# The Pool engine's accumulation of expert outputs: a one-partition scratch tile and a small copy ahead of each accumulating DMA

A Trainium2 kernel in raw Bass, reviewed for correctness before it was run.

## The reference

~~~python
import numpy as np
import jax
import jax.numpy as jnp
def _softmax(x, axis=-1):
    return jax.nn.softmax(x, axis=axis)
def _gelu(x):
    return jax.nn.gelu(x, approximate=True)
def _silu(x):
    return jax.nn.silu(x)
def _sigmoid(x):
    return jax.nn.sigmoid(x)
def _layernorm(x, axis=-1, eps=1e-05):
    m = jnp.mean(x, axis=axis, keepdims=True)
    v = jnp.var(x, axis=axis, keepdims=True)
    return (x - m) / jnp.sqrt(v + eps)
def _scatter_add(tgt, idx, src, axis=0):
    return tgt.at[idx].add(src)
def _segment_sum(src, seg, n):
    return jax.ops.segment_sum(src, seg, n)
kernel_name = 'mk_flamingo_gated_d2_seqx_r4_0b75fa'
def setup_inputs(seed: int=0):
    np.random.seed(seed)
    _w = jnp.asarray
    def _rec_inputs():
        import jax
        import jax.numpy as jnp
        _rk = jax.random.key(seed)
        x = 7.22e-05 + 1 * jax.random.normal(jax.random.fold_in(_rk, 1), (2, 1024, 256), jnp.float32)
        _lenS = 1024 - jax.random.randint(jax.random.fold_in(_rk, 7), (2,), 0, max(1, 1024 // 4) + 1, jnp.int32)
        _lenS2 = 77 - jax.random.randint(jax.random.fold_in(_rk, 8), (2,), 0, max(1, 77 // 4) + 1, jnp.int32)
        _ctx_1024P = jax.random.normal(jax.random.fold_in(_rk, 11), (2, 16, 256), jnp.float32)
        _ctx_1024c = jax.random.dirichlet(jax.random.fold_in(_rk, 511), 0.3 * jnp.ones((16,), jnp.float32), (2, 77))
        _ctx_1024t = jnp.einsum('bsk,bkd->bsd', _ctx_1024c, _ctx_1024P)
        _ctx_1024t = _ctx_1024t * jax.lax.rsqrt(jnp.mean(jnp.square(_ctx_1024t)) + 1e-12) * 0.953939
        ctx_1024 = 4.13588e-05 + 0.999923 * (_ctx_1024t + 0.3 * jax.random.normal(jax.random.fold_in(_rk, 611), (2, 77, 256), jnp.float32))
        _validS = jnp.arange(1024)[None, :] < _lenS[:, None]
        _validS2 = jnp.arange(77)[None, :] < _lenS2[:, None]
        _causal = jnp.tril(jnp.ones((1024, 1024), dtype=bool))
        mask_BxSxS2_bk1 = jnp.broadcast_to(_validS2[:, None, :], (2, 1024, 77))
        mask_BxS2_bk1 = jnp.broadcast_to(_validS2[:, :], (2, 77))
        _g = jax.random.normal(jax.random.fold_in(_rk, 9001), (2, 2), jnp.float32)
        _g = jnp.sign(_g) * jnp.maximum(jnp.abs(_g), 1.0) + (_g == 0) * 1.0
        g_xattn = _g[0]
        g_ffn = _g[1]
        return (x, ctx_1024, mask_BxSxS2_bk1, mask_BxS2_bk1, g_xattn, g_ffn)
    x, ctx_1024, mask_BxSxS2_bk1, mask_BxS2_bk1, g_xattn, g_ffn = _rec_inputs()
    def _L0_xattn_setup():
        import jax, jax.numpy as jnp
        import numpy as np
        HIDDEN = 256
        NUM_HEADS = 16
        DK = 64
        DV = 64
        NEG_INF = -1000000000.0
        key = jax.random.key(seed)
        ks = jax.random.split(key, 12)
        B, S = (4, 512)
        scale = 0.02
        return {'q_hidden_inputs': jax.random.normal(ks[0], (B, S, HIDDEN), dtype=jnp.float32), 'k_hidden_inputs': jax.random.normal(ks[1], (B, S, HIDDEN), dtype=jnp.float32), 'v_hidden_inputs': jax.random.normal(ks[2], (B, S, HIDDEN), dtype=jnp.float32), 'mask': jax.random.randint(ks[3], (B, S, S), 0, 2) > 0, 'wq': jax.random.normal(ks[4], (NUM_HEADS, HIDDEN, DK), dtype=jnp.float32) * scale, 'bq': jax.random.normal(ks[5], (NUM_HEADS, DK), dtype=jnp.float32) * scale, 'wk': jax.random.normal(ks[6], (NUM_HEADS, HIDDEN, DK), dtype=jnp.float32) * scale, 'bk': jax.random.normal(ks[7], (NUM_HEADS, DK), dtype=jnp.float32) * scale, 'wv': jax.random.normal(ks[8], (NUM_HEADS, HIDDEN, DV), dtype=jnp.float32) * scale, 'bv': jax.random.normal(ks[9], (NUM_HEADS, DV), dtype=jnp.float32) * scale, 'wo': jax.random.normal(ks[10], (NUM_HEADS * DV, HIDDEN), dtype=jnp.float32) * scale, 'bo': jax.random.normal(ks[11], (HIDDEN,), dtype=jnp.float32) * scale}
    _L0_xattn_all = _L0_xattn_setup()
    _L0_xattn_in = {k: v for k, v in _L0_xattn_all.items() if k in ('wq', 'bq', 'wk', 'bk', 'wv', 'bv', 'wo', 'bo')}
    del _L0_xattn_all
    def _L0_ffn_setup():
        import jax, jax.numpy as jnp
        import numpy as np
        B, S, DIM = (4, 1024, 256)
        BASE_COUPLING = 0.1
        NUM_CYCLES = 3
        def _gelu(x):
            return jax.nn.gelu(x, approximate=False)
        def _coupling_net(h, w1, b1, w2, b2, w3, b3, w4, b4):
            h = _gelu(h @ w1 + b1)
            h = _gelu(h @ w2 + b2)
            h = _gelu(h @ w3 + b3)
            return jax.nn.sigmoid(h @ w4 + b4)
        def _global_net(h, w1, b1, w2, b2, w3, b3):
            h = _gelu(h @ w1 + b1)
            h = _gelu(h @ w2 + b2)
            return jax.nn.sigmoid(h @ w3 + b3)
        def _twist(x):
            o_r, o_i, p_r, p_i = jnp.split(x, 4, axis=-1)
            return jnp.concatenate([p_r, -p_i, -o_r, o_i], axis=-1)
        key = jax.random.key(seed)
        ks = jax.random.split(key, 9)
        d = DIM
        def w(k, fan_in, fan_out):
            return jax.random.normal(k, (fan_in, fan_out), dtype=jnp.float32) / np.sqrt(fan_in).astype(np.float32)
        inp = {'x': jax.random.normal(ks[0], (B, S, d), dtype=jnp.float32)}
        cn_dims = [(d, d), (d, d // 2), (d // 2, d // 4), (d // 4, 1)]
        for i, (a, b) in enumerate(cn_dims):
            inp[f'cn_w{i + 1}'] = w(ks[1 + i], a, b)
            inp[f'cn_b{i + 1}'] = jnp.zeros((b,), dtype=jnp.float32)
        gc_dims = [(d, d // 2), (d // 2, d // 4), (d // 4, 1)]
        for i, (a, b) in enumerate(gc_dims):
            inp[f'gc_w{i + 1}'] = w(ks[5 + i], a, b)
            inp[f'gc_b{i + 1}'] = jnp.zeros((b,), dtype=jnp.float32)
        inp['adaptive_range'] = jnp.full((1,), 0.2, dtype=jnp.float32)
        return inp
    _L0_ffn_all = _L0_ffn_setup()
    _L0_ffn_in = {k: v for k, v in _L0_ffn_all.items() if k in ('cn_w1', 'cn_b1', 'cn_w2', 'cn_b2', 'cn_w3', 'cn_b3', 'cn_w4', 'cn_b4', 'gc_w1', 'gc_b1', 'gc_w2', 'gc_b2', 'gc_w3', 'gc_b3', 'adaptive_range')}
    del _L0_ffn_all
    def _L1_xattn_setup():
        import jax, jax.numpy as jnp
        import numpy as np
        B, S, T, D, H = (4, 512, 512, 256, 16)
        HD = D // H
        key = jax.random.key(seed)
        ks = jax.random.split(key, 7)
        src = jax.random.normal(ks[0], (B, S, D), dtype=jnp.float32)
        tgt = jax.random.normal(ks[1], (B, T, D), dtype=jnp.float32)
        attention_mask = jax.random.bernoulli(ks[2], 0.9, (B, S))
        scale = 1.0 / np.sqrt(D)
        Wq = jax.random.normal(ks[3], (D, D), dtype=jnp.float32) * scale
        Wk = jax.random.normal(ks[4], (D, D), dtype=jnp.float32) * scale
        Wv = jax.random.normal(ks[5], (D, D), dtype=jnp.float32) * scale
        Wo = jax.random.normal(ks[6], (D, D), dtype=jnp.float32) * scale
        return {'src': src, 'tgt': tgt, 'attention_mask': attention_mask, 'Wq': Wq, 'Wk': Wk, 'Wv': Wv, 'Wo': Wo}
    _L1_xattn_all = _L1_xattn_setup()
    _L1_xattn_in = {k: v for k, v in _L1_xattn_all.items() if k in ('Wq', 'Wk', 'Wv', 'Wo')}
    del _L1_xattn_all
    def _L1_ffn_setup():
        import jax, jax.numpy as jnp
        import numpy as np
        D_MODEL = 256
        NUM_EXPERTS = 8
        HIDDEN = 512
        TOP_K = 2
        SHARED_HIDDEN = 512
        BATCH, SEQ = (4, 512)
        key = jax.random.key(seed)
        ks = jax.random.split(key, 8)
        s = 1.0 / np.sqrt(D_MODEL)
        sh = 1.0 / np.sqrt(HIDDEN)
        return {'x': jax.random.normal(ks[0], (BATCH, SEQ, D_MODEL), dtype=jnp.float32), 'w_router': jax.random.normal(ks[1], (D_MODEL, NUM_EXPERTS), dtype=jnp.float32) * s, 'w1': jax.random.normal(ks[2], (NUM_EXPERTS, D_MODEL, HIDDEN), dtype=jnp.float32) * s, 'w3': jax.random.normal(ks[3], (NUM_EXPERTS, D_MODEL, HIDDEN), dtype=jnp.float32) * s, 'w2': jax.random.normal(ks[4], (NUM_EXPERTS, HIDDEN, D_MODEL), dtype=jnp.float32) * sh, 'ws1': jax.random.normal(ks[5], (D_MODEL, SHARED_HIDDEN), dtype=jnp.float32) * s, 'ws3': jax.random.normal(ks[6], (D_MODEL, SHARED_HIDDEN), dtype=jnp.float32) * s, 'ws2': jax.random.normal(ks[7], (SHARED_HIDDEN, D_MODEL), dtype=jnp.float32) * sh}
    _L1_ffn_all = _L1_ffn_setup()
    _L1_ffn_in = {k: v for k, v in _L1_ffn_all.items() if k in ('w_router', 'w1', 'w3', 'w2', 'ws1', 'ws3', 'ws2')}
    del _L1_ffn_all
    return {'x': x, 'ctx_1024': ctx_1024, 'mask_BxSxS2_bk1': mask_BxSxS2_bk1, 'mask_BxS2_bk1': mask_BxS2_bk1, 'g_xattn': g_xattn, 'g_ffn': g_ffn, 'L0_xattn_wq': _L0_xattn_in['wq'], 'L0_xattn_bq': _L0_xattn_in['bq'], 'L0_xattn_wk': _L0_xattn_in['wk'], 'L0_xattn_bk': _L0_xattn_in['bk'], 'L0_xattn_wv': _L0_xattn_in['wv'], 'L0_xattn_bv': _L0_xattn_in['bv'], 'L0_xattn_wo': _L0_xattn_in['wo'], 'L0_xattn_bo': _L0_xattn_in['bo'], 'L0_ffn_cn_w1': _L0_ffn_in['cn_w1'], 'L0_ffn_cn_b1': _L0_ffn_in['cn_b1'], 'L0_ffn_cn_w2': _L0_ffn_in['cn_w2'], 'L0_ffn_cn_b2': _L0_ffn_in['cn_b2'], 'L0_ffn_cn_w3': _L0_ffn_in['cn_w3'], 'L0_ffn_cn_b3': _L0_ffn_in['cn_b3'], 'L0_ffn_cn_w4': _L0_ffn_in['cn_w4'], 'L0_ffn_cn_b4': _L0_ffn_in['cn_b4'], 'L0_ffn_gc_w1': _L0_ffn_in['gc_w1'], 'L0_ffn_gc_b1': _L0_ffn_in['gc_b1'], 'L0_ffn_gc_w2': _L0_ffn_in['gc_w2'], 'L0_ffn_gc_b2': _L0_ffn_in['gc_b2'], 'L0_ffn_gc_w3': _L0_ffn_in['gc_w3'], 'L0_ffn_gc_b3': _L0_ffn_in['gc_b3'], 'L0_ffn_adaptive_range': _L0_ffn_in['adaptive_range'], 'L1_xattn_Wq': _L1_xattn_in['Wq'], 'L1_xattn_Wk': _L1_xattn_in['Wk'], 'L1_xattn_Wv': _L1_xattn_in['Wv'], 'L1_xattn_Wo': _L1_xattn_in['Wo'], 'L1_ffn_w_router': _L1_ffn_in['w_router'], 'L1_ffn_w1': _L1_ffn_in['w1'], 'L1_ffn_w3': _L1_ffn_in['w3'], 'L1_ffn_w2': _L1_ffn_in['w2'], 'L1_ffn_ws1': _L1_ffn_in['ws1'], 'L1_ffn_ws3': _L1_ffn_in['ws3'], 'L1_ffn_ws2': _L1_ffn_in['ws2']}
def reference(x, ctx_1024, mask_BxSxS2_bk1, mask_BxS2_bk1, g_xattn, g_ffn, L0_xattn_wq, L0_xattn_bq, L0_xattn_wk, L0_xattn_bk, L0_xattn_wv, L0_xattn_bv, L0_xattn_wo, L0_xattn_bo, L0_ffn_cn_w1, L0_ffn_cn_b1, L0_ffn_cn_w2, L0_ffn_cn_b2, L0_ffn_cn_w3, L0_ffn_cn_b3, L0_ffn_cn_w4, L0_ffn_cn_b4, L0_ffn_gc_w1, L0_ffn_gc_b1, L0_ffn_gc_w2, L0_ffn_gc_b2, L0_ffn_gc_w3, L0_ffn_gc_b3, L0_ffn_adaptive_range, L1_xattn_Wq, L1_xattn_Wk, L1_xattn_Wv, L1_xattn_Wo, L1_ffn_w_router, L1_ffn_w1, L1_ffn_w3, L1_ffn_w2, L1_ffn_ws1, L1_ffn_ws3, L1_ffn_ws2):
    import jax
    import jax.numpy as jnp
    def _L0_xattn_ref(q_hidden_inputs, k_hidden_inputs, v_hidden_inputs, mask, wq, bq, wk, bk, wv, bv, wo, bo):
        import jax, jax.numpy as jnp
        import numpy as np
        HIDDEN = 256
        NUM_HEADS = 16
        DK = 64
        DV = 64
        NEG_INF = -1000000000.0
        q = jnp.einsum('bsd,hdk->bhsk', q_hidden_inputs, wq) + bq[None, :, None, :]
        k = jnp.einsum('bsd,hdk->bhsk', k_hidden_inputs, wk) + bk[None, :, None, :]
        v = jnp.einsum('bsd,hdv->bhsv', v_hidden_inputs, wv) + bv[None, :, None, :]
        scores = jnp.einsum('bhsk,bhtk->bhst', q, k) / jnp.sqrt(jnp.float32(DK))
        scores = jnp.where(mask[:, None, :, :], scores, NEG_INF)
        attn = jax.nn.softmax(scores, axis=-1)
        out = jnp.einsum('bhst,bhtv->bhsv', attn, v)
        B, H, Sq, Dv = out.shape
        out = jnp.transpose(out, (0, 2, 1, 3)).reshape(B, Sq, H * Dv)
        return out @ wo + bo
    def _L0_ffn_ref(x, cn_w1, cn_b1, cn_w2, cn_b2, cn_w3, cn_b3, cn_w4, cn_b4, gc_w1, gc_b1, gc_w2, gc_b2, gc_w3, gc_b3, adaptive_range):
        import jax, jax.numpy as jnp
        import numpy as np
        B, S, DIM = (4, 1024, 256)
        BASE_COUPLING = 0.1
        NUM_CYCLES = 3
        def _gelu(x):
            return jax.nn.gelu(x, approximate=False)
        def _coupling_net(h, w1, b1, w2, b2, w3, b3, w4, b4):
            h = _gelu(h @ w1 + b1)
            h = _gelu(h @ w2 + b2)
            h = _gelu(h @ w3 + b3)
            return jax.nn.sigmoid(h @ w4 + b4)
        def _global_net(h, w1, b1, w2, b2, w3, b3):
            h = _gelu(h @ w1 + b1)
            h = _gelu(h @ w2 + b2)
            return jax.nn.sigmoid(h @ w3 + b3)
        def _twist(x):
            o_r, o_i, p_r, p_i = jnp.split(x, 4, axis=-1)
            return jnp.concatenate([p_r, -p_i, -o_r, o_i], axis=-1)
        global_context = x.mean(axis=1, keepdims=True)
        gf = _global_net(global_context, gc_w1, gc_b1, gc_w2, gc_b2, gc_w3, gc_b3)
        out = x
        for _ in range(NUM_CYCLES):
            tf = _coupling_net(out, cn_w1, cn_b1, cn_w2, cn_b2, cn_w3, cn_b3, cn_w4, cn_b4)
            combined = 0.7 * gf + 0.3 * tf
            coupling = BASE_COUPLING + adaptive_range * (combined - 0.5) * 2.0
            out = out + coupling * _twist(out)
        return out
    def _L1_xattn_ref(src, tgt, attention_mask, Wq, Wk, Wv, Wo):
        import jax, jax.numpy as jnp
        import numpy as np
        B, S, T, D, H = (4, 512, 512, 256, 16)
        HD = D // H
        b, s, d = src.shape
        t = tgt.shape[1]
        q = (tgt @ Wq.T).reshape(b, t, H, HD).transpose(0, 2, 1, 3)
        k = (src @ Wk.T).reshape(b, s, H, HD).transpose(0, 2, 1, 3)
        v = (src @ Wv.T).reshape(b, s, H, HD).transpose(0, 2, 1, 3)
        scores = jnp.einsum('bhtd,bhsd->bhts', q, k) / np.sqrt(HD)
        mask = attention_mask[:, None, None, :]
        scores = jnp.where(mask, scores, -jnp.inf)
        attn = jax.nn.softmax(scores, axis=-1)
        out = jnp.einsum('bhts,bhsd->bhtd', attn, v)
        out = out.transpose(0, 2, 1, 3).reshape(b, t, d)
        return out @ Wo.T
    def _L1_ffn_ref(x, w_router, w1, w3, w2, ws1, ws3, ws2):
        import jax, jax.numpy as jnp
        import numpy as np
        D_MODEL = 256
        NUM_EXPERTS = 8
        HIDDEN = 512
        TOP_K = 2
        SHARED_HIDDEN = 512
        BATCH, SEQ = (4, 512)
        orig_shape = x.shape
        xf = x.reshape(-1, D_MODEL)
        T = xf.shape[0]
        logits = xf @ w_router
        scores = jax.nn.softmax(logits, axis=-1)
        expert_weights, expert_indices = jax.lax.top_k(scores, TOP_K)
        cw = jnp.zeros((T, NUM_EXPERTS), dtype=xf.dtype)
        cw = cw.at[jnp.arange(T)[:, None], expert_indices].add(expert_weights)
        h = jax.nn.silu(jnp.einsum('td,edh->teh', xf, w1)) * jnp.einsum('td,edh->teh', xf, w3)
        y = jnp.einsum('teh,ehd->ted', h, w2)
        moe_out = jnp.einsum('te,ted->td', cw, y)
        shared = jax.nn.silu(xf @ ws1) * (xf @ ws3) @ ws2
        out = shared / (TOP_K + 1) + moe_out * (TOP_K / (TOP_K + 1))
        return out.reshape(orig_shape)
    x = x + jnp.tanh(g_xattn[0]) * _L0_xattn_ref(_layernorm(x, axis=-1), ctx_1024, ctx_1024, mask_BxSxS2_bk1, L0_xattn_wq, L0_xattn_bq, L0_xattn_wk, L0_xattn_bk, L0_xattn_wv, L0_xattn_bv, L0_xattn_wo, L0_xattn_bo)
    x = x + jnp.tanh(g_ffn[0]) * _L0_ffn_ref(_layernorm(x, axis=-1), L0_ffn_cn_w1, L0_ffn_cn_b1, L0_ffn_cn_w2, L0_ffn_cn_b2, L0_ffn_cn_w3, L0_ffn_cn_b3, L0_ffn_cn_w4, L0_ffn_cn_b4, L0_ffn_gc_w1, L0_ffn_gc_b1, L0_ffn_gc_w2, L0_ffn_gc_b2, L0_ffn_gc_w3, L0_ffn_gc_b3, L0_ffn_adaptive_range)
    x = x + jnp.tanh(g_xattn[1]) * _L1_xattn_ref(ctx_1024, _layernorm(x, axis=-1), mask_BxS2_bk1, L1_xattn_Wq, L1_xattn_Wk, L1_xattn_Wv, L1_xattn_Wo)
    x = x + jnp.tanh(g_ffn[1]) * _L1_ffn_ref(_layernorm(x, axis=-1), L1_ffn_w_router, L1_ffn_w1, L1_ffn_w3, L1_ffn_w2, L1_ffn_ws1, L1_ffn_ws3, L1_ffn_ws2)
    return x
_drawn_inputs = setup_inputs
def setup_inputs(seed=0):
    import zlib
    import numpy as np
    out = dict(_drawn_inputs(seed))
    spreads = {'g_ffn': (-1.0, 0.554),
     'L0_ffn_cn_b1': (0.0, 0.8),
     'L0_ffn_cn_b2': (0.0, 2.0),
     'L0_ffn_cn_b3': (0.0, 0.713),
     'L0_ffn_gc_b1': (0.0, 0.785),
     'L0_ffn_gc_b2': (0.0, 0.47)}
    factors = {'L0_xattn_wq': 8.0,
     'L0_xattn_bq': 23.801,
     'L0_xattn_wk': 8.0,
     'L0_xattn_bk': 64.0,
     'L0_xattn_bv': 4.321,
     'L0_xattn_bo': 3.376,
     'L0_ffn_gc_w1': 5.345,
     'L0_ffn_gc_w2': 4.46}
    for name, (base, spread) in spreads.items():
        noise = np.random.default_rng([zlib.crc32(name.encode()), seed]).standard_normal(out[name].shape)
        drawn = base * np.exp(spread * noise) if base else spread * noise
        out[name] = jnp.asarray(drawn.astype(out[name].dtype))
    for name, factor in factors.items():
        out[name] = (out[name] * factor).astype(out[name].dtype)
    return out
~~~

## The kernel before

This version passed the check below.

Parts that the change does not touch are left out, as marked.

~~~python
from contextlib import ExitStack
import concourse.bass as bass
from concourse import mybir
P = 128
B, S, D = 2, 1024, 256
T = B * S // P
TB = T // B
KD = D // P
NK = 77
H = 16
DK = 64
HD = D // H
PAIRS = H // 2
PW = 2 * NK
HK = H * NK
HALF = HK // 2
KC = (HK + P - 1) // P
LASTK = HK - (KC - 1) * P
BO_ROW = 96
UNITS = [(0, 6), (6, 12), (12, 16)]
PTG = [(0, 4), (4, 8), (8, KC)]
ZS = PW + P
ZN = PAIRS * ZS + P
ZL = 104
Z1 = ZL + HALF + 48
G4 = 512
NG = B * S // G4
NE = 8
F = 512
FC = F // P
GROUPS = [0, 8, 4, 12]
SLOTS = 2 * B * S // P + NE - 1
RW = D + 2
EPS = 1e-5
BIG = 1e30
F32 = mybir.dt.float32
BF16 = mybir.dt.bfloat16
I32 = mybir.dt.int32
U32 = mybir.dt.uint32
ALU = mybir.AluOpType
ACT = mybir.ActivationFunctionType
AX = mybir.AxisListType
C_ID = 0
C_UP = C_ID + P
C_BD = C_UP + P
C_IN = C_BD + 8
C_RE = C_IN + KC * 3
C_TH = C_RE + NE
C_SL = C_TH + T
C_SG = C_SL + SLOTS
C_TK = C_SG + 1
C_SP = C_TK + T
C_N = C_SP + 1
V_GX, V_GF, V_AR, V_GB3, V_CB4 = 0, 2, 4, 5, 6
V_CB1, V_CB2, V_CB3, V_GB1, V_GB2 = 7, 9, 10, 11, 12
V_BK, V_BV, V_BQ = 13, 21, 29
V_N = 37
def heads_of(c):
    last = min(c * P + P, HK) - 1
    return c * P // NK, last // NK - c * P // NK + 1
class Chain:
    def __init__(self, eng, sem):
        self.eng, self.sem, self.base, self.n = eng, sem, 0, 0
    def __call__(self, ins):
        ins.then_inc(self.sem, 1)
        self.n += 1
        self.eng.wait_ge(self.sem, self.base + self.n)
    def mark(self, ins):
        ins.then_inc(self.sem, 1)
        self.n += 1
    def sync(self):
        self.eng.wait_ge(self.sem, self.base + self.n)
    def enter(self, turn, each):
        self.at = self.n + (self.base if isinstance(self.base, int) else 0)
        self.base, self.n, self.each = self.at + turn * each, 0, each
    def leave(self, turns):
        assert self.n == self.each, (self.n, self.each)
        self.base, self.n = self.at + turns * self.each, 0
def after(eng, sem, value):
    if not isinstance(value, int) or value > 0:
        eng.wait_ge(sem, value)
def halves_of(c):
    h0, n = heads_of(c)
    return sorted({h0 // 8, (h0 + n - 1) // 8})
def spread(ap, axis, shape):
    return ap.unsqueeze(axis).to_broadcast(shape)
def build(nc, x, ctxT, maskT, mask1, consts, small, wk0, wv0, wq0T, wo0, bo0, cw1, cw2, cw3, cw4,
          gw1, gw2, gw3, wq1, wk1, wv1, wo1, wr, w1, w3, w2, ws1, ws3, ws2, out, dbg=None):
    st = ExitStack()
    with st:
        def sb(name, cols, dt=F32, rows=P):
            return st.enter_context(nc.sbuf_tensor(name, [rows] + (cols if isinstance(cols, list) else [cols]), dt))
        def sem(name):
            return st.enter_context(nc.semaphore(name))
        ps = st.enter_context(nc.psum_tensor("ps", [P, 8, 512], F32))
        xs = sb("x_rows", [T, D])
        con = sb("consts_sb", C_N)
        par = sb("params_sb", V_N)
        ctx = sb("ctx_sb", [KD, B * NK])
        early = sb("early", 2 * NE * KD * F)
        middle = sb("middle", NE * FC * D + T * RW)
        work = sb("work", 7424)
        late = sb("late", 7168)
        mrow_u8 = sb("mask_row_u8", [B, NK], mybir.dt.uint8, 1)
        mrf = sb("mask_row_f", [B, NK], rows=1); mval = sb("mask_valid", [4], rows=1)
        masks = sb("masks", 4 * HK // 2 + B * S // 2 + B * S // 4)
        stats = sb("stats", [T, 6]); mv = sb("mean_var", [T, 2])
        vare = sb("var_eps", T); rstd = sb("rstd", T); mhalf = sb("minus_half", T)
        mx = sb("maxes", H); den = sb("den", H); rden = sb("rden", H)
        gate = sb("gates", 4); gw = sb("gate_work", 8)
        ones_bf = sb("ones_bf", P, BF16)
        up_bf = sb("upper_bf", P, BF16)
        csum = sb("feature_sums", [KD, NG])
        gcx = sb("gc_x", [KD, B]); gh1 = sb("gc_h1", B); gh2 = sb("gc_h2", B, rows=64); gtan = sb("gc_tanh", B)
        cpl = sb("coupling", 4); hb = sb("half_biases", 2)
        def cut(region, at, shape):
            n = 1
            for s in shape:
                n *= s
            v = region[:, at:at + n]
            if len(shape) == 1:
                return v
            names = "abcd"[:len(shape)]
            return v.rearrange(f"p ({' '.join(names)}) -> p {' '.join(names)}", **dict(zip(names[1:], shape[1:])))
        ident = con[:, C_ID:C_ID + P]
        wk_s = cut(early, 0, [KD, H * DK]); wv_s = cut(early, 2048, [KD, H * DK])
        wq_s = cut(early, 4096, [PAIRS, D]); wo_s = cut(early, 6144, [PAIRS, D])
        kbd = cut(early, 8192, [B, PAIRS, PW])
        zv = cut(early, 8192 + B * PAIRS * PW, [B, ZN])
        z1 = cut(early, 0, [B, 2, Z1])
        w13 = cut(early, 0, [NE, 2, KD, F])
        gk = cut(middle, 0, [B, KD, HK])
        vo = cut(middle, B * KD * HK, [B, KC, D])
        st_x = cut(early, 0, [KD, NG, G4])
        xng = cut(early, 4096, [NG, 4, D])
        h1 = [cut(early, 8192 + 1024 * p, [2, G4]) for p in range(2)]
        h2 = [cut(early, 10240 + 512 * p, [G4]) for p in range(2)]
        h3 = [cut(early, 11264 + 512 * p, [G4]) for p in range(2)]
        tt = [cut(early, 12288 + 512 * p, [G4]) for p in range(2)]
        cs = cut(early, 13312, [G4]); u0 = cut(early, 13824, [G4]); u1 = cut(early, 14336, [G4])
        w2s = cut(middle, 0, [NE, FC, D])
        trow = cut(middle, NE * FC * D, [T, RW])
        xn4 = trow[:, :, 0:D]
        xn = [cut(work, 256 * p, [D]) for p in range(2)]
        xnT = [cut(work, 512 + 256 * p, [KD, P]) for p in range(2)]
        qT = [cut(work, 1024 + 256 * p, [KD, P]) for p in range(2)]
        sc = [cut(work, 1536 + HK * p, [HK]) for p in range(2)]
        pt = [cut(work, 4000 + KC * P * p, [KC, P]) for p in range(2)]
        att = cut(work, 6560, [D]); attT = cut(work, 6816, [KD, P])
        h = HK // 2
        mrhs = [masks[0:80, h * b:h * b + h].bitcast(BF16) for b in range(B)]
        mrow = [masks[0:1, h * (2 + b):h * (3 + b)].bitcast(BF16) for b in range(B)]
        mlhs = masks[0:80, 4 * h:4 * h + B * S // 2].bitcast(BF16).rearrange("p (b s) -> p b s", b=B)
        mask_u8 = masks[0:NK, 4 * h + B * S // 2:4 * h + B * S // 2 + B * S // 4].bitcast(
            mybir.dt.uint8).rearrange("p (b s) -> p b s", b=B)
        crow = cut(work, 1536, [B, HK])
        cb = middle[0:1, 10112:10112 + 3 * HK // 2].bitcast(BF16).rearrange("p (n k) -> p n k", n=3)
        kb1 = cut(late, 0, [B, 2, HALF])
        va = cut(late, B * 2 * HALF, [B, KC, 3, HD + 1])
        lw = B * 2 * HALF + B * KC * 3 * (HD + 1)
        wq1s = cut(late, lw, [KD, D]); wo1s = cut(late, lw + 512, [KD, D])
        wk1s = cut(late, lw + 1024, [KD, D]); wv1s = cut(late, lw + 1536, [KD, D])
        nets = lw + 2048
        fw1 = cut(late, nets, [KD, 256]); fw2 = cut(late, nets + 512, [KD, P]); fw3 = cut(late, nets + 768, [64])
        fw4 = late[0:64, nets + 832:nets + 960]
        gwt1 = cut(late, nets + 960, [KD, P]); gwt2 = cut(late, nets + 1216, [64])
        gwt3 = late[0:64, nets + 1280:nets + 1408]
        sw13 = cut(late, 0, [2, KD, F]); sw2 = cut(late, 2048, [FC, D]); xTs = cut(late, 3072, [NG, KD, G4])
        xT = [xTs[:, (o + 2) % NG, :, :] for o in range(NG)]
        sil_s = cut(work, 0, [G4]); hs = cut(work, 512, [FC, G4])
        xg = [cut(work, 2560 + RW * p, [RW]) for p in range(2)]
        xgT = [cut(work, 3076 + 256 * p, [KD, P]) for p in range(2)]
        sil = [cut(work, 3588 + 512 * p, [F]) for p in range(2)]
        hh = [cut(work, 4612 + 512 * p, [F]) for p in range(2)]
        hT = [cut(work, 512 * p, [FC, P]) for p in range(2)]
        yo = [cut(work, 1024 + 256 * p, [D]) for p in range(2)]
        wrs = sb("w_router", [KD, NE])
        lg, lg2, ra, oh0, oh1, esc, tot0, tot1, rank = [cut(masks, T * NE * n, [T, NE]) for n in range(9)]
        cmp_ = cut(masks, T * NE * 9, [NE, T]); scmp = cut(masks, T * NE * 10, [SLOTS, NE])
        oh, tot = [oh0, oh1], [tot0, tot1]
        m1 = sb("top1", T); m2 = sb("top2", T); r1 = sb("route_r", T)
        esum = sb("route_sum", T); ersum = sb("route_rsum", T)
        wt = [sb(f"route_w{k}", T) for k in range(2)]
        msk = sb("route_mask", [T, NE], BF16)
        cnt = sb("route_count", NE); ntl = sb("route_tiles", NE)
        bs = [sb(f"route_base{k}", NE) for k in range(2)]
        sexp = sb("slot_expert_f", SLOTS)
        sei = sb("slot_expert", SLOTS, I32)
        pos = sb("row_f", T)
        idx = [sb(f"row_index{k}", T, U32) for k in range(2)]
        spare = work[:, 7424 - RW:7424]
        slot_meta = sb("slot_tokens", [SLOTS, 2])
        to = [sb(f"out_index{k}", 1, U32) for k in range(2)]
        rows_in = nc.dram_tensor("expert_rows", (SLOTS * P, RW), F32, kind="Internal").ap()
        names = """ld_x ld_par ld_con zv_zero ld_ctx ld_k ld_q ld_v ld_o ld_mask ld_bo ld_ffn ld_l1 ld_crow ld_w13 ld_w2 ld_sh ld_sh2
        dve_seq act_seq pool_seq var_done rstd_done memset_done gate_done
        su_mm su_kv su_crow su_crow_bf su_g_mm su_g su_v_mm su_v bo_done ones_done su1_mm su1_dve su1_tm su1_t mask_done
        n_xn n_tx n_xt n_sc n_sub n_exp n_p n_tp n_pt n_pv n_res
        f_xn f_tx f_ev f_gcx f_gmm f_gact f_cpl f_l1 f_l2 f_l3 f_l4 f_a1 f_a2 f_a3 f_a4 f_upd f_bt f_res
        a_xn a_tx a_xt a_qm a_q a_sc a_sub a_exp a_tp a_pt a_pv a_att a_at a_atT a_wo a_res
        r_xn r_tx r_ev r_lg r_lgc r_e r_esc r_mask r_rank r_pos r_zero r_row r_scat0 r_scat1
        s_h s_sil s_hs s_y s_res e_ld0 e_ld1 e_tx e_xt e_h e_sil e_hh e_th e_hTa e_hTv e_y e_yc e_meta e_to e_add st_out""".split()
        q = {n: sem(n) for n in names}
        def tile_of(i, k):
            return i + k // 2 + (k % 2) * TB
        def ffn_group(n):
            return n // 2 % 2 + 2 * (n % 2)
        block = st.enter_context(nc.Block())
        @block.sync
        def _(sp):
            sp.dma_start(ctx[:], ctxT).then_inc(q["ld_ctx"], 16)
            sp.dma_start(wk_s, wk0.rearrange("(k p) n -> p k n", p=P)).then_inc(q["ld_k"], 16)
            sp.dma_start(wv_s, wv0.rearrange("(k p) n -> p k n", p=P)).then_inc(q["ld_v"], 16)
            sp.dma_start(wq_s, wq0T.rearrange("(j p) n -> p j n", p=P)).then_inc(q["ld_q"], 16)
            sp.dma_start(wo_s, wo0.rearrange("(j p) n -> p j n", p=P)).then_inc(q["ld_o"], 16)
            for n in range(4):
                sp.dma_start(xs[:, 4 * n:4 * n + 4, :],
                             x[512 * n:512 * n + 512, :].rearrange("(t p) d -> p t d", p=P)).then_inc(q["ld_x"], 16)
            for dst, src in ((wk1s, wk1), (wv1s, wv1), (wq1s, wq1), (wo1s, wo1)):
                sp.dma_start(dst, src.rearrange("(k p) n -> p k n", p=P)).then_inc(q["ld_l1"], 16)
            for dst, src in ((fw1[:], cw1.rearrange("(k p) n -> p k n", p=P)),
                             (fw2[:], cw2.rearrange("(k p) n -> p k n", p=P)), (fw3[:], cw3), (fw4[:], cw4),
                             (gwt1[:], gw1.rearrange("(k p) n -> p k n", p=P)), (gwt2[:], gw2), (gwt3[:], gw3),
                             (wrs[:], wr.rearrange("(k p) n -> p k n", p=P))):
                sp.dma_start(dst, src).then_inc(q["ld_ffn"], 16)
            for b in range(B):
                sp.wait_ge(q["su_crow_bf"], b + 1)
                for n in range(3):
                    sp.dma_start(mrhs[b][NK + n:NK + n + 1, :], cb[:, n, :]).then_inc(q["ld_crow"], 16)
                sp.wait_ge(q["ld_crow"], 48 * (b + 1))
            sp.wait_ge(q["su_v"], B * KC // 2)
            for b in range(B):
                sp.dma_start(vo[BO_ROW:BO_ROW + 1, b, KC - 1, :], bo0).then_inc(q["ld_bo"], 16)
            sp.wait_ge(q["memset_done"], 1)
            for s in range(SLOTS):
                sp.dma_start(rows_in[s * P:(s + 1) * P, :], spare).then_inc(q["r_zero"], 16)
            sp.dma_start(out[T * P:(T + 1) * P, :], spare[:, 0:D]).then_inc(q["st_out"], 16)
            sp.wait_ge(q["n_pv"], T)
            for e in range(NE):
                sp.dma_start(w2s[:, e, :, :], w2[e].rearrange("(f p) d -> p f d", p=P)).then_inc(q["ld_w2"], 16)
            sp.wait_ge(q["f_bt"], T // 2)
            for e in range(NE):
                sp.dma_start(w13[:, e, 0, :, :], w1[e].rearrange("(k p) n -> p k n", p=P)).then_inc(q["ld_w13"], 16)
                sp.dma_start(w13[:, e, 1, :, :], w3[e].rearrange("(k p) n -> p k n", p=P)).then_inc(q["ld_w13"], 16)
            sp.wait_ge(q["a_sc"], 3 * T)
            sp.dma_start(sw13[:, 0, :, :], ws1.rearrange("(k p) n -> p k n", p=P)).then_inc(q["ld_sh"], 16)
            sp.dma_start(sw13[:, 1, :, :], ws3.rearrange("(k p) n -> p k n", p=P)).then_inc(q["ld_sh"], 16)
            sp.wait_ge(q["a_pv"], T)
            sp.dma_start(sw2, ws2.rearrange("(f p) d -> p f d", p=P)).then_inc(q["ld_sh2"], 16)
            def store(o):
                sp.wait_ge(q["s_res"], 2 * o + 2)
                t = GROUPS[o]
                sp.dma_start(out[t * P:(t + 4) * P, :].rearrange("(t p) d -> p t d", p=P),
                             xs[:, t:t + 4, :]).then_inc(q["st_out"], 16)
            for o in range(NG - 1):
                store(o)
            sp.wait_ge(q["r_scat0"], T * 16)
            sp.wait_ge(q["r_scat1"], T * 16)
            def load(i, k):
                s = 2 * i + k
                after(sp, q["e_tx"], s - 1)
                after(sp, q["e_meta"], s - 1)
                sp.dma_start(xg[k], rows_in[bass.ds(s * P, P), :]).then_inc(q[f"e_ld{k}"], 16)
            load(0, 0)
            load(0, 1)
            store(NG - 1)
            with sp.Fori(1, SLOTS // 2) as i:
                load(i, 0)
                load(i, 1)
            load(SLOTS // 2, 0)
        @block.gpsimd
        def _(pool):
            pool.dma_start(par[:], small).then_inc(q["ld_par"], 16)
            pool.dma_start(con[:], consts).then_inc(q["ld_con"], 16)
            pool.dma_start(mask_u8[:], maskT).then_inc(q["ld_mask"], 16)
            pool.dma_start(mrow_u8[:], mask1).then_inc(q["ld_mask"], 16)
            nc.gpsimd.memset(zv.rearrange("p b n -> p (b n)"), 0.0).then_inc(q["zv_zero"], 1)
            nc.gpsimd.memset(mhalf[:], -0.5).then_inc(q["pool_seq"], 1)
            pool.wait_ge(q["pool_seq"], 1)
            for n in range(7):
                pool.wait_ge(q["var_done"], n + 1)
                nc.gpsimd.tensor_tensor(rstd[:], vare[:], mhalf[:], ALU.pow).then_inc(q["rstd_done"], 1)
            pool.wait_ge(q["r_zero"], 16 * SLOTS)
            for k in range(2):
                pool.wait_ge(q["r_row"], k + 1)
                for t in range(T):
                    pool.indirect_dma_start(rows_in[:, :], bass.IndirectOffsetOnAxis(ap=idx[k][:, t:t + 1], axis=0),
                                            trow[:, t, :], None).then_inc(q[f"r_scat{k}"], 16)
            def accumulate(i, k):
                s = 2 * i + k
                pool.wait_ge(q["e_yc"], s + 1)
                after(pool, q["e_add"], 16 * s)
                pool.indirect_dma_start(out[:, :], bass.IndirectOffsetOnAxis(ap=to[k][:, 0:1], axis=0),
                                        yo[k], None, compute_op=ALU.add).then_inc(q["e_add"], 16)
            pool.wait_ge(q["st_out"], 16 * (NG + 1))
            accumulate(0, 0)
            accumulate(0, 1)
            with pool.Fori(1, SLOTS // 2) as i:
                accumulate(i, 0)
                accumulate(i, 1)
            accumulate(SLOTS // 2, 0)
            pool.wait_ge(q["e_add"], 16 * SLOTS)
        @block.tensor
        def _(pe):
            def mm(o, l, r, start=True, stop=True, **kw):
                return nc.tensor.matmul(o, l, r, start=start, stop=stop, **kw)
            def tr(o, i, rows=P):
                return nc.tensor.transpose(o, i, ident[0:rows, 0:rows])
            pe.wait_ge(q["ld_ctx"], 16)
            for w, (ws, ready) in enumerate(((wk_s, "ld_k"), (wv_s, "ld_v"))):
                pe.wait_ge(q[ready], 16)
                for u in range(3):
                    for j in range(3 * u, min(3 * u + 3, PAIRS)):
                        o = ps[:, 3 * w + u, PW * (j - 3 * u):PW * (j - 3 * u) + PW]
                        for k in range(KD):
                            last = mm(o, ws[:, k, P * j:P * j + P], ctx[:, k, :], k == 0, k == KD - 1)
                    last.then_inc(q["su_mm"], 1)
            pe.wait_ge(q["ld_q"], 16)
            pe.wait_ge(q["ld_par"], 16)
            def bq_k(b):
                for u in range(3):
                    for j in range(3 * u, min(3 * u + 3, PAIRS)):
                        o = ps[0:1, u, PW * (j - 3 * u):PW * (j - 3 * u) + PW]
                        last = mm(o, par[:, V_BQ + j:V_BQ + j + 1], kbd[:, b, j, :])
                    last.then_inc(q["su_mm"], 1)
            pe.wait_ge(q["su_kv"], 3)
            bq_k(0)
            pe.wait_ge(q["su_kv"], 6)
            for n in range(6 * B):
                b, m, u = n // 6, n // 3 % 2, n % 3
                after(pe, q["su_g"], n - 4)
                for j in range(3 * u, min(3 * u + 3, PAIRS)):
                    o = ps[:, 3 + n % 5, PW * (j - 3 * u):PW * (j - 3 * u) + PW]
                    last = mm(o, wq_s[:, j, P * m:P * m + P], kbd[:, b, j, :])
                last.then_inc(q["su_g_mm"], 1)
            pe.wait_ge(q["su_crow"], 1)
            bq_k(1)
            pe.wait_ge(q["ld_l1"], 64)
            pe.wait_ge(q["su_g"], 6 * B)
            for w, ws in enumerate((wk1s, wv1s)):
                for m in range(2):
                    for k in range(KD):
                        last = mm(ps[:, 3 + w, PW * m:PW * m + PW], ws[:, k, P * m:P * m + P], ctx[:, k, :],
                                  k == 0, k == KD - 1)
                last.then_inc(q["su1_mm"], 1)
            pe.wait_ge(q["ld_o"], 16)
            for b in range(B):
                for n in range(KC // 2):
                    m = b * (KC // 2) + n
                    after(pe, q["su_v"], m - 2)
                    for c in (2 * n, 2 * n + 1):
                        js = range(c * P // PW, (min(c * P + P, HK) - 1) // PW + 1)
                        for j in js:
                            at = P + ZS * j + c * P - PW * j
                            last = mm(ps[:, 5 + m % 3, D * (c % 2):D * (c % 2) + D], zv[:, b, at:at + P],
                                      wo_s[:, j, :], j == js[0], j == js[-1])
                    last.then_inc(q["su_v_mm"], 1)
            pe.wait_ge(q["su1_dve"], 2)
            pe.wait_ge(q["su_crow"], 2)
            pe.wait_ge(q["ld_con"], 16)
            for b in range(B):
                for c in range(KC):
                    n = KC * b + c
                    after(pe, q["su1_t"], n - 3)
                    for m in halves_of(c):
                        at = ZL + c * P - HALF * m
                        last = tr(ps[:, n % 4, P * m:P * m + P], z1[:, b, m, at:at + P])
                    last.then_inc(q["su1_tm"], 1)
            def xt(i, k, pre):
                t = 2 * i + k
                pe.wait_ge(q[pre + "_xn"], t + 1)
                after(pe, q["n_xt" if pre == "n" else "a_q"], t)
                for m in range(KD):
                    last = tr(ps[:, 5, P * m:P * m + P], xn[k % 2][:, P * m:P * m + P])
                last.then_inc(q[pre + "_tx"], 1)
            def trans_p(i, k, pre, ready, groups=(0, 1, 2)):
                t = 2 * i + k
                pe.wait_ge(q[pre + ready], t + 1)
                for j in groups:
                    c0, c1 = PTG[j]
                    after(pe, q[pre + "_pt"], 3 * t + j - 1)
                    for c in range(c0, c1):
                        w = min(P, HK - P * c)
                        last = tr(ps[0:w, 3 + (k + j) % 2, P * (c - c0):P * (c - c0) + P],
                                  sc[k % 2][:, P * c:P * c + w])
                    last.then_inc(q[pre + "_tp"], 1)
            def scores0(i, k):
                t = 2 * i + k
                p = k % 2
                pe.wait_ge(q["n_xt"], t + 1)
                for u, (a, z) in enumerate(UNITS):
                    after(pe, q["n_sub"], 3 * t - 2 + u)
                    n = NK * (z - a)
                    for m in range(KD):
                        mm(ps[:, u, 0:n], xnT[p][:, m, :], gk[:, p, m, NK * a:NK * z], m == 0, False)
                    mm(ps[:, u, 0:n], mlhs[:, p, bass.ds((i + k // 2) * P, P)], mrhs[p][:, NK * a:NK * z],
                       False, True).then_inc(q["n_sc"], 1)
            def pv0(i, k):
                t = 2 * i + k
                p = k % 2
                after(pe, q["n_res"], t - 1)
                for c in range(KC):
                    if c % 4 == 0:
                        pe.wait_ge(q["n_pt"], 3 * t + c // 4 + 1)
                    last = mm(ps[:, 6 + p, 0:D], pt[p][:, c, :], vo[:, p, c, :], c == 0, c == KC - 1)
                last.then_inc(q["n_pv"], 1)
            def step0(i, k, prev=True, nxt=True):
                scores0(i, k)
                if prev:
                    trans_p(i, k - 1, "n", "_p")
                if nxt:
                    xt(i, k + 1, "n")
                if prev:
                    pv0(i, k - 1)
            pe.wait_ge(q["su_v"], B * KC // 2)
            pe.wait_ge(q["bo_done"], 1)
            pe.wait_ge(q["ld_crow"], 48 * B)
            pe.wait_ge(q["mask_done"], 1)
            pe.wait_ge(q["su1_t"], B * KC)
            xt(0, 0, "n")
            step0(0, 0, prev=False)
            step0(0, 1)
            step0(1, 0)
            step0(1, 1)
            with pe.Fori(2, TB - 1) as i:
                step0(i, 0)
                step0(i, 1)
            step0(TB - 1, 0)
            step0(TB - 1, 1, nxt=False)
            def to_columns(n, banks):
                g = ffn_group(n)
                pe.wait_ge(q["f_xn"], 4 * n + 4)
                for m in range(KD):
                    for j in range(4):
                        last = tr(ps[:, banks[m], P * j:P * j + P], xng[:, g, j, P * m:P * m + P])
                    last.then_inc(q["f_tx"], 1)
            def net1(n):
                g = ffn_group(n)
                pe.wait_ge(q["f_upd"], n + 1)
                for o in range(2):
                    for m in range(KD):
                        last = mm(ps[:, 4 * (n % 2) + o, :], fw1[:, m, P * o:P * o + P], st_x[:, m, g, :],
                                  m == 0, m == KD - 1)
                    last.then_inc(q["f_l1"], 1)
            def net2(n):
                pe.wait_ge(q["f_a1"], 2 * n + 2)
                after(pe, q["f_a4"], n - 1)
                for m in range(KD):
                    last = mm(ps[:, 4 * (n % 2) + 2, :], fw2[:, m, :], h1[n % 2][:, m, :], m == 0, m == KD - 1)
                last.then_inc(q["f_l2"], 1)
            def net3(n):
                pe.wait_ge(q["f_a2"], n + 1)
                mm(ps[0:64, 4 * (n % 2) + 3, :], fw3[:], h2[n % 2]).then_inc(q["f_l3"], 1)
            def net4(n):
                pe.wait_ge(q["f_a3"], n + 1)
                mm(ps[:, 4 * (n % 2) + 2, :], fw4[:], h3[n % 2][0:64, :]).then_inc(q["f_l4"], 1)
            def to_rows(n, banks):
                g = ffn_group(n)
                pe.wait_ge(q["f_upd"], 2 * NG + n + 5)
                for u in range(2):
                    for j in range(2):
                        for m in range(KD):
                            at = P * (2 * u + j)
                            last = tr(ps[:, banks[u], D * j + P * m:D * j + P * m + P], st_x[:, m, g, at:at + P])
                    last.then_inc(q["f_bt"], 1)
            pe.wait_ge(q["n_sub"], 3 * T)
            pe.wait_ge(q["n_xt"], T)
            to_columns(0, (0, 1))
            to_columns(1, (2, 5))
            trans_p(TB - 1, 1, "n", "_p")
            pe.wait_ge(q["ld_ffn"], 128)
            net1(0)
            pv0(TB - 1, 1)
            pe.wait_ge(q["n_pt"], 3 * T)
            net1(1)
            net2(0)
            pe.wait_ge(q["n_res"], T)
            net2(1)
            to_columns(2, (0, 1))
            to_columns(3, (4, 5))
            net3(0)
            net3(1)
            net4(0)
            net4(1)
            pe.wait_ge(q["f_gcx"], 1)
            for m in range(KD):
                last = mm(ps[:, 3, 0:B], gwt1[:, m, :], gcx[:, m, :], m == 0, m == KD - 1)
            last.then_inc(q["f_gmm"], 1)
            net1(2)
            pe.wait_ge(q["f_gact"], 1)
            mm(ps[0:64, 3, 0:B], gwt2[:], gh1[:]).then_inc(q["f_gmm"], 1)
            net1(3)
            pe.wait_ge(q["f_gact"], 2)
            mm(ps[:, 3, 0:B], gwt3[:], gh2[:]).then_inc(q["f_gmm"], 1)
            net2(2)
# ... lines 496 to 942 left out
        def _(dve):
# ... lines 944 to 959 left out
            for w, col in enumerate((V_BK, V_BV)):
                if w == 1:
                    dve.wait_ge(q["zv_zero"], 1)
                for u in range(3):
                    j0, j1 = 3 * u, min(3 * u + 3, PAIRS)
                    dve.wait_ge(q["su_mm"], 3 * w + u + 1)
                    for r in range(2):
                        rows = slice(64 * r, 64 * r + 64)
                        src = ps[rows, 3 * w + u, 0:PW * (j1 - j0)].rearrange("p (j b t) -> p j b t", b=B, t=NK)
                        for b in range(B):
                            if w == 0:
                                o = kbd[rows, b, j0:j1, NK * r:NK * r + NK]
                            else:
                                o = zv[rows, b, P:P + PAIRS * ZS].rearrange("p (j s) -> p j s", s=ZS)[
                                    :, j0:j1, NK * r:NK * r + NK]
                            last = v.tensor_tensor(o, src[:, :, b, :],
                                                   spread(par[rows, col + j0:col + j1], 2, [64, j1 - j0, NK]), ALU.add)
                    last.then_inc(q["su_kv"], 1)
            def bq_parts(b):
# ... lines 979 to 1345 left out
def kernel(**inputs):
# ... lines 1347 to 1397 left out
    for name, value in arrays.items():
        value = np.ascontiguousarray(value)
        given[f"in_{name}"] = value
        aps[name] = nc.dram_tensor(f"in_{name}", value.shape, mybir.dt.from_np(value.dtype), kind="ExternalInput").ap()
    out = nc.dram_tensor("out_rows", (B * S + P, D), F32, kind="ExternalOutput").ap()
# ... lines 1403 to 1406 left out
~~~

## The change

The Pool stream adds the experts' rows into `out` with one accumulating indirect DMA per slot. The change puts a real Pool instruction between the two semaphore waits and each DMA. It copies one element of a small zeroed scratch tile, `turn`, so each slot takes its turn on the engine before its descriptors are generated. The two loop phases use separate destination columns and read columns that no copy rewrites, so the numerical result should not change.

~~~diff
--- before.py
+++ after.py
@@ -189,8 +189,9 @@
         pos = sb("row_f", T)
         idx = [sb(f"row_index{k}", T, U32) for k in range(2)]
         spare = work[:, 7424 - RW:7424]
         slot_meta = sb("slot_tokens", [SLOTS, 2])
+        turn = sb("turn", 4, rows=1)
         to = [sb(f"out_index{k}", 1, U32) for k in range(2)]
         rows_in = nc.dram_tensor("expert_rows", (SLOTS * P, RW), F32, kind="Internal").ap()
         names = """ld_x ld_par ld_con zv_zero ld_ctx ld_k ld_q ld_v ld_o ld_mask ld_bo ld_ffn ld_l1 ld_crow ld_w13 ld_w2 ld_sh ld_sh2
         dve_seq act_seq pool_seq var_done rstd_done memset_done gate_done
@@ -289,10 +290,12 @@
             def accumulate(i, k):
                 s = 2 * i + k
                 pool.wait_ge(q["e_yc"], s + 1)
                 after(pool, q["e_add"], 16 * s)
+                nc.gpsimd.tensor_copy(turn[:, k:k + 1], turn[:, k + 2:k + 3])
                 pool.indirect_dma_start(out[:, :], bass.IndirectOffsetOnAxis(ap=to[k][:, 0:1], axis=0),
                                         yo[k], None, compute_op=ALU.add).then_inc(q["e_add"], 16)
+            nc.gpsimd.memset(turn[:], 0.0)
             pool.wait_ge(q["st_out"], 16 * (NG + 1))
             accumulate(0, 0)
             accumulate(0, 1)
             with pool.Fori(1, SLOTS // 2) as i:
~~~

## The check

The check is the build for the chip, then a run in the instruction-level simulator with its race detector on. The run must end, and the outputs must be finite and agree with the reference within bounds. The ways it can end:

A. it passes
B. a data race: two accesses to the same memory (SBUF, PSUM or DRAM) that nothing orders, a PSUM bank conflict among them
C. a semaphore race: a wait that different increments can meet, or an increment or clear that is not ordered with a wait and can change what the wait sees
D. deadlock or hang: instructions wait on each other for ever, whether the build finds the cycle, the simulator stops, or the run times out
E. NaN or inf turns up in an output or on the way
F. wrong values: finite, but they differ from the reference by more than the check allows
G. a read of memory that was never written or still holds another tile's data, or an access out of bounds
H. the build refuses the kernel: no space, an operand or instruction that the hardware rules do not allow, or a check of the builder such as low-precision accumulation
I. the chip stops the program with an error

## The review, before the run

**What changed.** There is one new SBUF tensor `turn` (1 partition, 4 fp32), one Pool memset of it, and one Pool `tensor_copy` per slot. No semaphore, wait value, DMA or other tensor is altered.

**Counts.** `accumulate` runs for s = 0, 1, then twice per trip for i = 1..18, then s = 38. That makes 39 DMAs of 16 each, which matches the final `pool.wait_ge(q["e_add"], 16 * SLOTS)`. The copy carries no increment, so `e_add` is as before. The waits on `e_yc` and `st_out` are also unchanged. Nothing new waits, so no new deadlock or semaphore race appears.

**Space.** The visible tensors come to 212,506 bytes per partition. With each rounded to 32 bytes, that is 212,792. The Trainium skill's SBUF page gives about 208 KiB usable. `turn` adds 32 after rounding, giving 212,824, so by that figure it fits with little left. A few hidden constants could make this tight, but an overflow is unlikely.

**Operands.** A `[1, 1]` fp32 copy within SBUF on Pool is legal. The columns are k+2 (2 or 3) into k (0 or 1), so they are in bounds and do not overlap within one instruction. PSUM is not touched.

**Initialisation.** `nc.gpsimd.memset(turn[:], 0.0)` precedes the first copy in the Pool stream and covers all four columns. In the simulator's execution order the copy reads zeros, not unwritten memory.

**Values.** No other engine reads `turn`, and `yo`, `to` and `out` are used as before. The outputs should be numerically identical.

**Other engines.** `turn` is a new allocation and not a cut of `work` or `late`, so it aliases nothing in flight.

**Ordering of `turn` itself.** This place deserves the least trust.
- The memset has no `then_inc`. After it Pool waits on `st_out >= 80` and `e_yc >= 1`. Neither is incremented by the memset or by anything that waited for it.
- The first `tensor_copy(turn[:, 0:1], turn[:, 2:3])` therefore reads column 2 and rewrites column 0 with only Pool program order behind the memset. That is a read-after-write and a write-after-write.
- `accumulate(0, 1)` waits for `e_add >= 16`. That shows the preceding DMA landed, not that the memset or the copy completed, because neither signals.
- Across trips, copy(i, 0) and copy(i+1, 0) both write column 0, and no copy ever signals completion.

The kernel treats this case differently elsewhere on the same engine. `memset(mhalf[:], -0.5).then_inc(q["pool_seq"], 1)` is followed by `pool.wait_ge(q["pool_seq"], 1)` before the `pow` that reads `mhalf`. `Chain.__call__` likewise waits after each dependent instruction on its engine. That discipline suggests the race detector does not accept program order as completion.

The argument for passing is that the tile lives on partition 0 only. The Trainium skill's GPSIMD reference warns about partitions that a different core wrote, and here one core does all the accesses in order. A detector that models Pool per core would accept this. One that asks for a semaphore path between every dependent pair would report the memset against the first copy.

The long wait for `e_yc` puts the two far apart in time, but elapsed time is not an ordering edge. The existing `pool_seq` wait tips the judgement towards a report.

**Chances.** A 0.36, B 0.55, C 0.01, D 0.01, E 0.005, F 0.01, G 0.01, H 0.04, I 0.005.

Forecast: B

## The result

The version failed with a data race.

~~~text
RaceCondition: Single-core race (core 0)
READ(turn) without proper synchronization with prior op WRITE(turn) which is Pool instruction #51, but this READ is only synchronized with Pool instructions through #18.
Prior Instruction I-326 :  PL Memset out=[dt.float32@turn_set:[[4, 1], [1, 4]]] mode=Const constant=0 
Current Instruction I-329 :  PL TensorCopy wait:S[e_yc]>=1 out=[dt.float32@turn_set:[[4, 1], [1, 1]]] in=[dt.float32@turn_set+2:[[4, 1], [1, 1]]] 
~~~

## The repair

A later version passed the same check. Against the failing version:

~~~diff
--- before.py
+++ after.py
@@ -184,29 +184,29 @@
         msk = sb("route_mask", [T, NE], BF16)
         cnt = sb("route_count", NE); ntl = sb("route_tiles", NE)
         bs = [sb(f"route_base{k}", NE) for k in range(2)]
         sexp = sb("slot_expert_f", SLOTS)
         sei = sb("slot_expert", SLOTS, I32)
         pos = sb("row_f", T)
         idx = [sb(f"row_index{k}", T, U32) for k in range(2)]
         spare = work[:, 7424 - RW:7424]
         slot_meta = sb("slot_tokens", [SLOTS, 2])
-        turn = sb("turn", 4, rows=1)
+        turn = sb("turn", 1)
         to = [sb(f"out_index{k}", 1, U32) for k in range(2)]
         rows_in = nc.dram_tensor("expert_rows", (SLOTS * P, RW), F32, kind="Internal").ap()
         names = """ld_x ld_par ld_con zv_zero ld_ctx ld_k ld_q ld_v ld_o ld_mask ld_bo ld_ffn ld_l1 ld_crow ld_w13 ld_w2 ld_sh ld_sh2
         dve_seq act_seq pool_seq var_done rstd_done memset_done gate_done
         su_mm su_kv su_crow su_crow_bf su_g_mm su_g su_v_mm su_v bo_done ones_done su1_mm su1_dve su1_tm su1_t mask_done
         n_xn n_tx n_xt n_sc n_sub n_exp n_p n_tp n_pt n_pv n_res
         f_xn f_tx f_ev f_gcx f_gmm f_gact f_cpl f_l1 f_l2 f_l3 f_l4 f_a1 f_a2 f_a3 f_a4 f_upd f_bt f_res
         a_xn a_tx a_xt a_qm a_q a_sc a_sub a_exp a_tp a_pt a_pv a_att a_at a_atT a_wo a_res
         r_xn r_tx r_ev r_lg r_lgc r_e r_esc r_mask r_rank r_pos r_zero r_row r_scat0 r_scat1
-        s_h s_sil s_hs s_y s_res e_ld0 e_ld1 e_tx e_xt e_h e_sil e_hh e_th e_hTa e_hTv e_y e_yc e_meta e_to e_add st_out""".split()
+        s_h s_sil s_hs s_y s_res e_ld0 e_ld1 e_tx e_xt e_h e_sil e_hh e_th e_hTa e_hTv e_y e_yc e_meta e_to e_turn e_add st_out""".split()
         q = {n: sem(n) for n in names}
         def tile_of(i, k):
             return i + k // 2 + (k % 2) * TB
         def ffn_group(n):
             return n // 2 % 2 + 2 * (n % 2)
         block = st.enter_context(nc.Block())
         @block.sync
         def _(sp):
             sp.dma_start(ctx[:], ctxT).then_inc(q["ld_ctx"], 16)
@@ -285,22 +285,22 @@
             for k in range(2):
                 pool.wait_ge(q["r_row"], k + 1)
                 for t in range(T):
                     pool.indirect_dma_start(rows_in[:, :], bass.IndirectOffsetOnAxis(ap=idx[k][:, t:t + 1], axis=0),
                                             trow[:, t, :], None).then_inc(q[f"r_scat{k}"], 16)
             def accumulate(i, k):
                 s = 2 * i + k
                 pool.wait_ge(q["e_yc"], s + 1)
                 after(pool, q["e_add"], 16 * s)
-                nc.gpsimd.tensor_copy(turn[:, k:k + 1], turn[:, k + 2:k + 3])
+                after(pool, q["e_turn"], s)
+                nc.gpsimd.tensor_tensor(turn[:], mhalf[:, 0:1], mhalf[:, 0:1], ALU.mult).then_inc(q["e_turn"], 1)
                 pool.indirect_dma_start(out[:, :], bass.IndirectOffsetOnAxis(ap=to[k][:, 0:1], axis=0),
                                         yo[k], None, compute_op=ALU.add).then_inc(q["e_add"], 16)
-            nc.gpsimd.memset(turn[:], 0.0)
             pool.wait_ge(q["st_out"], 16 * (NG + 1))
             accumulate(0, 0)
             accumulate(0, 1)
             with pool.Fori(1, SLOTS // 2) as i:
                 accumulate(i, 0)
                 accumulate(i, 1)
             accumulate(SLOTS // 2, 0)
             pool.wait_ge(q["e_add"], 16 * SLOTS)
         @block.tensor
~~~

## Which parts matter

Each of these was run through the same check:

- only the part of the repair at lines 193 to 193 (from `turn = sb("turn", 4, rows=1)`) of the failing version: was refused by the build ("IndexError: slice (Some(2), Some(3), None) for dimension 1 is out of range [0, 1] for [128, 1] /   line 1406, in kernel: build(nc, out=out, **aps) /   line 272, in build: @block.gpsimd")
- only the part of the repair at lines 203 to 203 (from `s_h s_sil s_hs s_y s_res e_ld0 e_ld1 e_tx e_xt e_h e_sil e_hh e_th e_h`) of the failing version: failed with a data race, as before
- the repair without its part at lines 193 to 193 (from `turn = sb("turn", 4, rows=1)`) of the failing version: was refused by the build ("AssertionError: tensor_tensor partition size mismatch: AP[0] has 1 partitions, AP[1] has 128 partitions /   line 1406, in kernel: build(nc, out=out, **aps) /   line 272, in build: @block.gpsimd")
- the repair without its part at lines 294 to 297 (from `nc.gpsimd.tensor_copy(turn[:, k:k + 1], turn[:, k + 2:k + 3])`) of the failing version: was refused by the build ("IndexError: slice (Some(2), Some(3), None) for dimension 1 is out of range [0, 1] for [128, 1] /   line 1406, in kernel: build(nc, out=out, **aps) /   line 272, in build: @block.gpsimd")

## Why

**The fault.** The change adds `nc.gpsimd.memset(turn[:], 0.0)` with no `then_inc`. Inside `accumulate` it then adds `nc.gpsimd.tensor_copy(turn[:, k:k + 1], turn[:, k + 2:k + 3])`, which reads a column that the memset wrote. Both are Pool instructions, and only program order stands between them.

**How the message arises.** The report names `Memset` I-326, which writes all four columns, and `TensorCopy` I-329, which reads `turn_set+2`, writes column 0 and waits for `e_yc` >= 1.
- With `s = 2 * i + k`, the wait `q["e_yc"], s + 1` equals 1 only at s = 0. Input column 2 and output column 0 also give k = 0, so this is the copy of `accumulate(0, 0)`.
- For s = 0 the call `after(pool, q["e_add"], 16 * s)` has value 0 and emits no wait.
- The remaining waits since the memset are on `st_out` and `e_yc`. The memset increments neither, and nothing that increments them has waited for the memset.

The detector counts the memset as Pool instruction #51. At the copy it can prove completion of Pool instructions only through #18, so the read is reported. Which instruction #18 is, and which wait established it, the output does not say.

**A second hazard, not reached.** No copy signals either, so a later copy with the same k rewrites the same column behind program order alone. The wait on `e_add` shows only that the previous accumulating DMA landed. No run reported this pair.

**What the repair does.** One hunk removes both hazards.
- It drops the memset and the reads of `turn`. The new instruction reads `mhalf`, whose memset increments `pool_seq` and is followed by `pool.wait_ge(q["pool_seq"], 1)` early in the Pool stream. The reported read-after-write no longer exists.
- The new `tensor_tensor` carries `.then_inc(q["e_turn"], 1)`, and `after(pool, q["e_turn"], s)` comes before it. Write number s therefore waits until all s earlier writes have signalled, which orders the writes to the shared column of `turn`.

This is real ordering by completion semaphores, plus the removal of a needless read. It is a cure and does not merely silence the check.

**What the partial runs show.**
- The semaphore name alone failed with a data race, as before. It only creates `e_turn`, which that version never uses.
- The new allocation alone was refused, because the old copy indexes columns that a one-column tile lacks. Leaving out the part at lines 294 to 297 was refused for the same reason.
- Leaving out the allocation was refused for a partition mismatch: `turn` had 1 partition and `mhalf[:, 0:1]` has 128. That line makes the new operands legal and does not order anything.

**What is not settled.** The removal of the memset and of the read of `turn`, and the `e_turn` increment and wait, lie in one hunk, so no run separates them. By the code, the first answers the reported pair and the second answers the write-after-write. No run shows whether dropping the memset and the read of `turn`, without the `e_turn` increment and wait, would leave the later race reported. Keeping the memset and giving it an increment and a wait would order the reported pair, but not the later copies (not run).

## On a chip

No harm on a chip is shown: nothing but these copies reads `turn`, so by the code a stale value could not reach `out`. The Trainium skill's GPSIMD reference describes stale reads where a different Q7 core wrote the partitions. Here a one-row tile lies within one core's partitions, so that description does not cover this case. It does not say that same-core accesses in program order are safe either, and no chip run is shown.

## The review in hindsight

The forecast was right, and the review named the very pair that the tool reported. The deciding step was "The memset has no `then_inc`", followed by checking that neither `st_out` nor `e_yc` is incremented by it or by anything that waited for it. The contrast with `memset(mhalf[:], -0.5).then_inc(q["pool_seq"], 1)` and its wait then showed how the same engine's stream orders such a pair elsewhere.

The 0.36 left on a pass rested on a detector that might accept same-core order on partition 0. The run shows that it does not: it asks for a wait or an explicit drain even between two Pool instructions on a one-row tile. The review's second hazard, the copies that rewrite a column across trips, was not reached by the run, though the repair orders those writes too. One slip did no harm: the visible tensors rounded to 32 bytes come to 212,800, not 212,792 (which is not a multiple of 32), and the version did build.

## What to carry to other kernels

When an instruction is added that reads or rewrites a tile written earlier on the same engine (matmuls on TensorE apart), look for a completion increment on the writer or on a later compute instruction of that engine and a wait for it, or for an explicit drain, before the next access. In this check, program order on Pool did not count, even for a one-partition scratch tile whose value nobody needs. For each wait that already stands between the two, trace who increments its semaphore: here it was neither the writer nor anything that had waited for it. A dummy instruction is safer when it reads a tile whose write has already been waited for, and when the next write of its own output waits for its completion signal.
